# A change to a kernel

A Trainium2 kernel in raw Bass. Each change is traced through the code before it is run; then its result is given, and at the end why.

## The reference

~~~python
import numpy as np
import jax
import jax.numpy as jnp
def _softmax(x, axis=-1):
    return jax.nn.softmax(x, axis=axis)
def _gelu(x):
    return jax.nn.gelu(x, approximate=True)
def _silu(x):
    return jax.nn.silu(x)
def _sigmoid(x):
    return jax.nn.sigmoid(x)
def _layernorm(x, axis=-1, eps=1e-05):
    m = jnp.mean(x, axis=axis, keepdims=True)
    v = jnp.var(x, axis=axis, keepdims=True)
    return (x - m) / jnp.sqrt(v + eps)
def _scatter_add(tgt, idx, src, axis=0):
    return tgt.at[idx].add(src)
def _segment_sum(src, seg, n):
    return jax.ops.segment_sum(src, seg, n)
kernel_name = 'mk_gnn_resnorm_d2_gnn_r8_bb72da'
def setup_inputs(seed: int=0):
    np.random.seed(seed)
    _w = jnp.asarray
    def _rec_inputs():
        import jax
        import jax.numpy as jnp
        _gk = jax.random.key(seed)
        x = -0.0003713 + 1 * jax.random.normal(jax.random.fold_in(_gk, 1), (6250, 128), jnp.float32)
        src = jax.random.randint(jax.random.fold_in(_gk, 2), (200000,), 0, 6250, jnp.int32)
        dst = jax.random.randint(jax.random.fold_in(_gk, 3), (200000,), 0, 6250, jnp.int32)
        _o = jnp.argsort(dst, stable=True)
        src = src[_o]
        dst = dst[_o]
        edge_type_32 = jax.random.randint(jax.random.fold_in(_gk, 13), (200000,), 0, 32, jnp.int32)
        edge_weight = jax.random.uniform(jax.random.fold_in(_gk, 14), (200000,), jnp.float32, 0.0, 0.999998)
        edge_weight1 = jax.random.uniform(jax.random.fold_in(_gk, 15), (200000, 1), jnp.float32, 0.0, 0.999998)
        return (x, src, dst, edge_type_32, edge_weight, edge_weight1)
    x, src, dst, edge_type_32, edge_weight, edge_weight1 = _rec_inputs()
    def _L0_gnn_setup():
        import jax, jax.numpy as jnp
        import numpy as np
        EPS_WSUM = 1e-12
        EPS_NORM = 1e-12
        def _weighted_neighbor_mean(x, src, dst, w):
            msgs = x[dst] * w[:, None]
            num_nodes = x.shape[0]
            agg = jax.ops.segment_sum(msgs, src, num_segments=num_nodes)
            wsum = jax.ops.segment_sum(w, src, num_segments=num_nodes)
            return agg / jnp.maximum(wsum, EPS_WSUM)[:, None]
        def _sage_layer(x, src, dst, w, W, b):
            neigh = _weighted_neighbor_mean(x, src, dst, w)
            h = jnp.concatenate([x, neigh], axis=1)
            h = h @ W.T + b
            return jax.nn.relu(h)
        key = jax.random.key(seed)
        ks = jax.random.split(key, 8)
        N, E, D = (12500, 100000, 128)
        x = jax.random.normal(ks[0], (N, D), dtype=jnp.float32)
        edge_index = jax.random.randint(ks[1], (2, E), 0, N, dtype=jnp.int64)
        edge_weight = jax.random.uniform(ks[2], (E,), dtype=jnp.float32)
        W1 = jax.random.normal(ks[3], (D, 2 * D), dtype=jnp.float32) * (1.0 / np.sqrt(2 * D))
        b1 = jnp.zeros((D,), dtype=jnp.float32)
        W2 = jax.random.normal(ks[4], (D, 2 * D), dtype=jnp.float32) * (1.0 / np.sqrt(2 * D))
        b2 = jnp.zeros((D,), dtype=jnp.float32)
        return {'x': x, 'edge_index': edge_index, 'edge_weight': edge_weight, 'W1': W1, 'b1': b1, 'W2': W2, 'b2': b2}
    _L0_gnn_all = _L0_gnn_setup()
    _L0_gnn_in = {k: v for k, v in _L0_gnn_all.items() if k in ('W1', 'b1', 'W2', 'b2')}
    del _L0_gnn_all
    def _L1_gnn_setup():
        import jax, jax.numpy as jnp
        import numpy as np
        N_NODES = 6250
        N_EDGES = 62500
        IN_FEAT = 128
        OUT_FEAT = 128
        NUM_RELS = 32
        NUM_BASES = 8
        key = jax.random.key(seed)
        ks = jax.random.split(key, 8)
        h = jax.random.normal(ks[0], (N_NODES, IN_FEAT), dtype=jnp.float32)
        src = jax.random.randint(ks[1], (N_EDGES,), 0, N_NODES, dtype=jnp.int32)
        dst = jax.random.randint(ks[2], (N_EDGES,), 0, N_NODES, dtype=jnp.int32)
        etype = jax.random.randint(ks[3], (N_EDGES,), 0, NUM_RELS, dtype=jnp.int32)
        norm = jax.random.uniform(ks[4], (N_EDGES, 1), dtype=jnp.float32)
        weight = jax.random.normal(ks[5], (NUM_BASES, IN_FEAT, OUT_FEAT), dtype=jnp.float32) * 0.05
        w_comp = jax.random.normal(ks[6], (NUM_RELS, NUM_BASES), dtype=jnp.float32) * 0.3
        bias_param = jax.random.normal(ks[7], (OUT_FEAT,), dtype=jnp.float32) * 0.05
        return {'h': h, 'src': src, 'dst': dst, 'etype': etype, 'norm': norm, 'weight': weight, 'w_comp': w_comp, 'bias_param': bias_param}
    _L1_gnn_all = _L1_gnn_setup()
    _L1_gnn_in = {k: v for k, v in _L1_gnn_all.items() if k in ('weight', 'w_comp', 'bias_param')}
    del _L1_gnn_all
    return {'x': x, 'src': src, 'dst': dst, 'edge_type_32': edge_type_32, 'edge_weight': edge_weight, 'edge_weight1': edge_weight1, 'L0_gnn_W1': _L0_gnn_in['W1'], 'L0_gnn_b1': _L0_gnn_in['b1'], 'L0_gnn_W2': _L0_gnn_in['W2'], 'L0_gnn_b2': _L0_gnn_in['b2'], 'L1_gnn_weight': _L1_gnn_in['weight'], 'L1_gnn_w_comp': _L1_gnn_in['w_comp'], 'L1_gnn_bias_param': _L1_gnn_in['bias_param']}
def reference(x, src, dst, edge_type_32, edge_weight, edge_weight1, L0_gnn_W1, L0_gnn_b1, L0_gnn_W2, L0_gnn_b2, L1_gnn_weight, L1_gnn_w_comp, L1_gnn_bias_param):
    import jax
    import jax.numpy as jnp
    def _L0_gnn_ref(x, edge_index, edge_weight, W1, b1, W2, b2):
        import jax, jax.numpy as jnp
        import numpy as np
        EPS_WSUM = 1e-12
        EPS_NORM = 1e-12
        def _weighted_neighbor_mean(x, src, dst, w):
            msgs = x[dst] * w[:, None]
            num_nodes = x.shape[0]
            agg = jax.ops.segment_sum(msgs, src, num_segments=num_nodes)
            wsum = jax.ops.segment_sum(w, src, num_segments=num_nodes)
            return agg / jnp.maximum(wsum, EPS_WSUM)[:, None]
        def _sage_layer(x, src, dst, w, W, b):
            neigh = _weighted_neighbor_mean(x, src, dst, w)
            h = jnp.concatenate([x, neigh], axis=1)
            h = h @ W.T + b
            return jax.nn.relu(h)
        src = edge_index[0]
        dst = edge_index[1]
        h = _sage_layer(x, src, dst, edge_weight, W1, b1)
        h = _sage_layer(h, src, dst, edge_weight, W2, b2)
        norm = jnp.linalg.norm(h, axis=1, keepdims=True)
        return h / jnp.maximum(norm, EPS_NORM)
    def _L1_gnn_ref(h, src, dst, etype, norm, weight, w_comp, bias_param):
        import jax, jax.numpy as jnp
        import numpy as np
        N_NODES = 6250
        N_EDGES = 62500
        IN_FEAT = 128
        OUT_FEAT = 128
        NUM_RELS = 32
        NUM_BASES = 8
        hsrc = h[src]
        coef = w_comp[etype]
        msg = jnp.zeros((hsrc.shape[0], weight.shape[2]), dtype=h.dtype)
        for b in range(weight.shape[0]):
            msg = msg + hsrc @ weight[b] * coef[:, b][:, None]
        msg = msg * norm
        node_repr = jax.ops.segment_sum(msg, dst, num_segments=h.shape[0])
        node_repr = node_repr + bias_param
        return jax.nn.relu(node_repr)
    edge_index = jnp.stack([src, dst])
    x = _layernorm(x + _L0_gnn_ref(x, edge_index, edge_weight, L0_gnn_W1, L0_gnn_b1, L0_gnn_W2, L0_gnn_b2), axis=-1)
    x = _layernorm(x + _L1_gnn_ref(x, src, dst, edge_type_32, edge_weight1, L1_gnn_weight, L1_gnn_w_comp, L1_gnn_bias_param), axis=-1)
    return x
_drawn_inputs = setup_inputs
def setup_inputs(seed=0):
    import zlib
    import numpy as np
    out = dict(_drawn_inputs(seed))
    spreads = {'L0_gnn_b1': (0.0, 0.565), 'L0_gnn_b2': (0.0, 0.343)}
    factors = {'edge_weight': 5.58}
    for name, (base, spread) in spreads.items():
        noise = np.random.default_rng([zlib.crc32(name.encode()), seed]).standard_normal(out[name].shape)
        drawn = base * np.exp(spread * noise) if base else spread * noise
        out[name] = jnp.asarray(drawn.astype(out[name].dtype))
    for name, factor in factors.items():
        out[name] = (out[name] * factor).astype(out[name].dtype)
    return out
~~~

## The kernel

This version passes the check below. Parts that the changes do not touch are left out, as marked.

~~~python
import numpy as np
import concourse.bass as bass
from concourse import mybir
from contextlib import ExitStack
P = 128
N, E, D = 6250, 200000, 128
RELS, BASES = 32, 8
NBLK = -(-N // P)
NPAD = NBLK * P
NFULL = N // P
NREST = N - NFULL * P
HI = NPAD // P
TBLK = 13
TILES = 1568
WHOLE = E // P
# ... lines 16 to 23 left out
BATCH = 16
RING1 = 32
BY_ACT = 8
BY_POOL = 5
ON_DVE = BATCH - BY_POOL
ROW_GROUPS = [range(0, 5), range(5, 11), range(11, 18), range(18, 25)]
# ... lines 30 to 46 stand in the diff
SLOTS = CLASSES * CLASS_TILES * P
PAD_RUN = SLOTS // P // 2
WIDE = 42
WIDE_BASIS = BASES * WIDE
STEPS = (TILES - REGION) // STEP_TILES
# ... lines 52 to 56 left out
F32, I32, F16, BF16 = mybir.dt.float32, mybir.dt.int32, mybir.dt.float16, mybir.dt.bfloat16
# ... lines 58 to 63 left out
    at = first
# ... lines 65 to 68 left out
FIRST_SCATTER = NBLK + 26
# ... lines 70 to 72 left out
OUT_BLOCKS = 4
# ... lines 74 to 101 left out
    step, ring, b = EVENTS[n]
    return "kept" if in_both(b) and ring == "gathered" else "joined" if in_both(b) else "rectified"
def reused(n):
    step, ring, b = EVENTS[n]
    return b + RING_BLOCKS <= (NBLK - 1 if ring == "gathered" else LAST_S)
def wraps(n):
    step, ring, b = EVENTS[n]
# ... lines 109 to 122 left out
for step in range(STEPS):
# ... lines 124 to 132 left out
UNITS += [(step, "result", m) for step in range(STEPS, OUT_AT[-1] + 1) for m in range(len(OUT_AT)) if OUT_AT[m] == step]
UNIT = {u: n for n, u in enumerate(UNITS)}
TYPED = -(-REGION // P)
# ... lines 136 to 148 stand in the diff
    return (STEP_TILES * step + PARTS_OF_STEP[i][1]) // PAIR + wraps_to(step - 1, "gathered")
def added_wide(step, i):
    return PER * min(step, GROUPS) + i + 1 + wraps_to(step - 1, "sorted")
def added_after(step, ring):
    if ring == "gathered":
        return STEP_TILES // PAIR * (step + 1) + wraps_to(step, ring)
    return PER * groups_to(step) + wraps_to(step, ring)
# ... lines 156 to 161 left out
HALF, QUART = 8, 4
# ... lines 163 to 165 left out
def regular(nc, flag, x, src, dst, etype, w, w1, lin1, b1, lin2, b2, Wrel, wcomp, brel, out):
    with ExitStack() as ctx:
        def sb(name, shape, dt=F32):
            return ctx.enter_context(nc.sbuf_tensor(name, shape, dt))
# ... lines 170 to 188 left out
        ones = sb("ones", [P, P])
# ... lines 190 to 195 left out
        bad = sb("bad", [P, 13])
        WT_sb = sb("WT_sb", [P, 4, D])
        bcol = sb("bcol", [P, 3])
        rel_of = sb("rel_of", [P, 2])
        base_of = sb("base_of", [P, 2 * CLASSES])
        ones_h = sb("ones_h", [P, 2], BF16)
        Wr = sb("Wr", [P, BASES, D])
        wcd = sb("wcd", [P, 4, BASES])
        eps_ln = sb("eps_ln", [P, 1])
        zero = sb("zero", [P, 1])
        begun = sb("begun", [P, 4])
# ... lines 207 to 213 stand in the diff
        K1T, K2T = h1_flat[:, 0:NWIN], h1_flat[:, NWIN:2 * NWIN]
        WWT = cut(0, NWIN)
        S1 = cut(3136, RING1 * M1).rearrange("p (r m) -> p r m", m=M1)
# ... lines 217 to 248 left out
        RELT = [cut(19328, 512), h1_flat[:, 5632:6144]]
        ETB = [cut(20864 + j * 512, 512).bitcast(I32) for j in range(2)]
# ... lines 251 to 259 left out
        HR2 = [h1_flat[:, 3584 + j * 512:4096 + j * 512] for j in range(2)]
        HY2 = [h1_flat[:, 4608 + j * 512:5120 + j * 512] for j in range(2)]
        HR_SORTED, HR_MIXED = cut(20352, 512), cut(19840, 512)
        PLACE = XT[:, 5368:5368 + STEP_TILES * SPAN].rearrange("p (t j) -> p t j", j=SPAN)
        ETB2 = [XT[:, 5504 + j * 64:5568 + j * 64].bitcast(F16) for j in range(2)]
        RELT2 = [XT[:, 5632 + j * P:5760 + j * P] for j in range(2)]
        COEF = [XT[:, 5888 + j * 136:6024 + j * 136] for j in range(2)]
        SROW = [XT[:, 4432 + j * 256:4688 + j * 256].bitcast(F16) for j in range(2)]
        PLACE2 = XT[:, 4944:4944 + PER * WIDE].rearrange("p (t j) -> p t j", j=WIDE)
# ... lines 269 to 281 stand in the diff
        EDGE_OF_CLASS = cut(21937, CLASSES + 1)
        PADS = cut(20700, 4 * PAD_RUN).rearrange("p (t a) -> p t a", a=4)
# ... lines 284 to 292 stand in the diff
            return PS[:, b * 512 + off:b * 512 + off + n]
        s_pre = sem("areas_preset")
        s_iota = sem("iota_made")
# ... lines 296 to 319 left out
        s_flag = sem("flag_set")
# ... lines 321 to 366 left out
        s_rel = sem("relations_marked")
        s_etb = [sem(f"types_spread{j}") for j in range(2)]
        s_etb2 = [sem(f"sorted_types_spread{j}") for j in range(2)]
        s_apart = sem("relations_apart")
# ... lines 371 to 392 left out
        s_memb = sem("members_marked")
# ... lines 394 to 396 left out
        s_rankc = sem("ranks_kept")
# ... lines 398 to 401 left out
        s_sortt = sem("sorted_transposed")
# ... lines 403 to 426 left out
            at, nb, b = CHUNKS[c]
            return LEFT_KEPT if c >= KEPT_CHUNK else XT[:, at * P:(at + nb) * P]
        def messages_of(c):
# ... lines 430 to 435 stand in the diff
        def kept_part(b):
            return KEPT[:, (b - FIRST_G) * P:(b - FIRST_G + 1) * P]
        def product_at():
# ... lines 439 to 442 left out
        def _(sp):
            NATDi, NATD2i = NATD.bitcast(I32), NATD2.bitcast(I32)
            def natural(to, t, loaded):
                sp.dma_start(to[:, 0:12, :], blocks_of(t, 0, P)).then_inc(loaded, 16)
                sp.dma_start(to[0:TAIL, 12, :], tiles_of(t, 12 * P * P, TAIL, P)).then_inc(loaded, 16)
                sp.dma_start(to[TAIL:TAIL + 1, 12, 0:HALF_TILE], tiles_of(t, WHOLE * P, 1, HALF_TILE)).then_inc(loaded, 16)
# ... lines 449 to 451 left out
            sp.dma_start(NATDi[TAIL:TAIL + 1, 12, 0:HALF_TILE], tiles_of(dst, WHOLE * P, 1, HALF_TILE)).then_inc(s_natd, 16)
# ... lines 453 to 455 left out
            sp.dma_start(bass.AP(dst_d.tensor, 0, [[P, P], [P * P, 12], [1, P]]), NATD[:, 0:12, 0:P]).then_inc(s_dstd, 16)
            sp.dma_start(bass.AP(dst_d.tensor, 12 * P * P, [[P, TAIL], [1, P]]), NATD[0:TAIL, 12, 0:P]).then_inc(s_dstd, 16)
            sp.dma_start(bass.AP(dst_d.tensor, WHOLE * P, [[P, 1], [1, HALF_TILE]]), NATD[TAIL:TAIL + 1, 12, 0:HALF_TILE]).then_inc(s_dstd, 16)
            sp.wait_ge(s_rec, 2)
            sp.wait_ge(s_recw, 1)
            sp.dma_start(bass.AP(rec_d.tensor, 0, [[3 * P, P], [3 * P * P, 12], [1, 3 * P]]), REC[:, 0:12, :]).then_inc(s_recd, 16)
            sp.dma_start(bass.AP(rec_d.tensor, 3 * 12 * P * P, [[3 * P, TAIL], [1, 3 * P]]), REC[0:TAIL, 12, :]).then_inc(s_recd, 16)
            sp.dma_start(bass.AP(rec_d.tensor, 3 * WHOLE * P, [[3 * P, 1], [1, 3 * HALF_TILE]]), REC[TAIL:TAIL + 1, 12, 0:3 * HALF_TILE]).then_inc(s_recd, 16)
            sp.dma_start(NATD2i[:, 0:12, :], blocks_of(dst, P, P)).then_inc(s_nat2, 16)
            sp.dma_start(NATD2i[0:TAIL - 1, 12, :], tiles_of(dst, P + 12 * P * P, TAIL - 1, P)).then_inc(s_nat2, 16)
            sp.dma_start(NATD2i[TAIL - 1:TAIL, 12, 0:HALF_TILE], tiles_of(dst, WHOLE * P, 1, HALF_TILE)).then_inc(s_nat2, 16)
# ... lines 467 to 471 left out
            for k in range(4):
                sp.dma_start(wcd[k * RELS:(k + 1) * RELS, k, :], wcomp).then_inc(s_small, 16)
# ... lines 474 to 500 left out
            def types_spread(s):
# ... lines 502 to 506 left out
                if s >= 2:
                    sp.wait_ge(s_rel, marked_to(s - 2))
                if s < GROUPS:
                    first = group_of(s) * PER * P
                    for c in range(PER):
                        sp.dma_start(ETB2[s % 2][c * RELS:(c + 1) * RELS, :], bass.AP(srel_d.tensor, first + c * P, [[0, RELS], [1, P]])).then_inc(s_etb2[s % 2], 16)
                for t in range(4):
# ... lines 514 to 520 stand in the diff
                if i >= 2:
                    sp.wait_ge(s_st2, i - 1)
                sp.dma_start(SROW[i % 2], bass.AP(srow_d.tensor, group_of(i) * PER * P, [[0, P], [1, PER * P]])).then_inc(s_srow[i % 2], 16)
            def stored(m):
# ... lines 525 to 566 left out
        def _(pool):
# ... lines 568 to 621 left out
            nc.gpsimd.iota(EDGE_OF_CLASS, [[CLASS_BLOCKS * P, CLASSES + 1]], base=0, channel_multiplier=0, allow_small_or_imprecise_dtypes=True).then_inc(s_sortc, 1)
            nc.gpsimd.iota(SPILL, [[P, REGION]], base=SLOTS, channel_multiplier=1, allow_small_or_imprecise_dtypes=True).then_inc(s_sortc, 1)
            pool.wait_ge(s_sortc, 5)
            nc.gpsimd.memset(PADS[:, :, 1:2], FAR).then_inc(s_sortc, 1)
            nc.gpsimd.affine_select(out=LATER, in_=LATER, compare_op=ALU.is_gt, fill=0.0, base=0,
                                    pattern=[[1, REGION]], channel_multiplier=-1).then_inc(s_sortc, 1)
# ... lines 628 to 646 left out
            pool.wait_ge(s_scat, 16 * REGION)
# ... lines 648 to 669 left out
        def _(act):
# ... lines 671 to 694 left out
            def tiles(k):
# ... lines 696 to 702 left out
            def weighted(n, q):
                if q == 0:
                    act.wait_ge(s_hot, n + 1)
                for i in (range(0, 4), range(4, BY_ACT))[q]:
                    v, r = n * BATCH + i, n % 2 * BATCH + i
                    nc.scalar.activation(S1[:, r, :], S1[:, r, :], ACT.Copy, scale=WWT[:, v:v + 1]).then_inc(s_wa, 1)
# ... lines 709 to 730 left out
            for a, t in enumerate((SRC, LOC, ET, NORM)):
# ... lines 732 to 736 left out
                nc.scalar.activation(R4[:, :, a], t[:, 0:REGION], ACT.Copy).then_inc(s_r4, 1)
# ... lines 738 to 740 left out
            for h in PARTS:
                n = min(P, REGION - h * P)
                nc.scalar.activation(TOTALS[0:n, :, h], bank(7, CLASSES, 256 + h * CLASSES)[0:n, :], ACT.Copy).then_inc(s_totc, 1)
            for c, (at, nb, b) in enumerate(CHUNKS):
                n = nb * P
                act.wait_ge(s_hT, c + 1)
                nc.scalar.activation(XT[:, cols(at, nb)], bank(7, n), ACT.Relu, bias=bcol[:, 0:1]).then_inc(s_h1T, 1)
# ... lines 748 to 756 left out
            def hidden(c):
# ... lines 758 to 761 left out
                nc.scalar.activation(HR[h][:, 0:n], bank(turned_bank(c), n), ACT.Relu, bias=bcol[:, 2:3]).then_inc(s_relu, 1)
            def squares(c):
# ... lines 764 to 766 left out
                for j in range(nb):
                    nc.scalar.activation(SQ[:, j * P:(j + 1) * P], bank(b, P, j * P), ACT.Square, accum_out=st[:, h, 0, j:j + 1]).then_inc(s_sq, 1)
                act.wait_ge(s_sq, at + nb)
                nc.scalar.activation(st[:, h, 1, 0:nb], st[:, h, 0, 0:nb], ACT.Sqrt).then_inc(s_nrm, 1)
            def deviation(c):
                nb, h = CHUNKS[c][1], c % 2
                act.wait_ge(s_var, c + 1)
                nc.scalar.activation(st[:, h, 3, 0:nb], mv[:, h, 0:nb, 1], ACT.Sqrt, bias=eps_ln[:, 0:1]).then_inc(s_std, 1)
# ... lines 775 to 806 left out
                if p == 2:
                    sorted_copied()
            nch = len(CHUNKS)
# ... lines 810 to 825 stand in the diff
                act.wait_ge(s_coef, s + 1)
                if s >= 2:
                    act.wait_ge(s_c, 2 * (s - 1))
                    act.wait_ge(s_c2, PER * groups_to(s - 2))
                n = (STEP_TILES + (PER if s < GROUPS else 0)) * BASES
# ... lines 831 to 842 left out
            def block_taken(n):
# ... lines 844 to 847 left out
                else:
# ... lines 849 to 853 left out
                    to = messages_of(c)[:, b % OUT_BLOCKS * P:(b % OUT_BLOCKS + 1) * P]
                    if consumed(n) == "joined":
                        act.wait_ge(s_join, b - FIRST_G + 1)
                        nc.scalar.activation(to, kept_part(b), ACT.Relu, bias=bcol[:, 1:2]).then_inc(s_act, 1)
                    else:
                        nc.scalar.activation(to, product_at(), ACT.Relu, bias=bcol[:, 1:2]).then_inc(s_act, 1)
# ... lines 860 to 864 left out
            def rooted(m):
# ... lines 866 to 868 left out
                nc.scalar.activation(st[:, h, 3, 0:nb], mv[:, h, 0:nb, 1], ACT.Sqrt, bias=eps_ln[:, 0:1]).then_inc(s_std, 1)
# ... lines 870 to 895 left out
        def _(pe):
            pe.wait_ge(s_const, 4)
            pe.wait_ge(s_ident, 2)
            for k in range(TBLK):
                pe.wait_ge(s_diag, k + 1)
                nc.tensor.matmul(bank(k // 4, P, k % 4 * P), ones[:], DIAG[:, k, :], start=True, stop=True).then_inc(s_heads, 1)
# ... lines 902 to 961 left out
            def weight_sums(c):
# ... lines 963 to 970 left out
                nc.tensor.matmul(bank(7, nb * P), ones[:], ACC[p % 2][:, off:off + nb * P], start=True, stop=True).then_inc(s_rs, 1)
            def linear(l, c):
# ... lines 973 to 975 left out
                to = 7
                if l:
                    to = turned_bank(c)
# ... lines 979 to 986 left out
                nc.tensor.matmul(bank(to, n), WT_sb[:, 2 * l + 1, :], NT[c % 2][:, 0:n], start=False, stop=True).then_inc(s_hT, 1)
            def turned(l, c):
# ... lines 989 to 991 left out
                else:
                    pe.wait_ge(s_h1T, c + 1)
                for j in range(nb):
# ... lines 995 to 1013 stand in the diff
                                                start=False, stop=(h == PARTS[-1]))
                last.then_inc(s_rank, 1)
            def sorted_transposed():
                pe.wait_ge(s_locn, 1)
                pe.wait_ge(s_sorted, 16)
                pe.wait_ge(s_y, PASS_CHUNKS[3][0])
                few = ident[0:GROUPS, 0:GROUPS]
                for c in range(PER):
# ... lines 1022 to 1028 stand in the diff
                    for k in range(NBLK):
                        n = (l * 4 + p) * NBLK + k
                        pe.wait_ge(s_ld[n % 4], 16 * (n // 4 + 1))
                        if k == 0 and l * 4 + p >= 2:
                            done = sum(len(PASS_CHUNKS[j % 4]) for j in range(l * 4 + p - 1))
# ... lines 1034 to 1039 left out
                        if l == 0 and p == 1 and k == 0:
                            pe.wait_ge(s_rankc, CLASSES)
# ... lines 1042 to 1069 left out
            def coefficients(s):
                pe.wait_ge(s_rel, marked_to(s))
# ... lines 1072 to 1140 left out
            def block_multiplied(n):
                step, ring, b = EVENTS[n]
                pe.wait_ge(s_addg if ring == "gathered" else s_adds, added_after(step, ring))
                pe.wait_ge(s_coefc, min(step + 4, STEPS))
# ... lines 1145 to 1203 left out
        def _(dve):
            n_chain = [0]
            def link(ins):
                n_chain[0] += 1
                ins.then_inc(s_dve, 1)
                dve.wait_ge(s_dve, n_chain[0])
            nc.vector.memset(ones[:], 1.0).then_inc(s_const, 1)
            nc.vector.memset(ones_h[:], 1.0).then_inc(s_const, 1)
# ... lines 1212 to 1235 left out
            def rows_found(g):
                ks = slice(ROW_GROUPS[g][0], ROW_GROUPS[g][-1] + 1)
                if ROW_GROUPS[g][0] >= BY_SIGN:
                    dve.wait_ge(s_sign, ks.stop - BY_SIGN)
# ... lines 1240 to 1242 left out
                nc.vector.tensor_copy(idx1[:, ks], cnt[:, 1, ks]).then_inc(s_idx1, 1)
            def offsets_found(g):
                ks = slice(ROW_GROUPS[g][0], ROW_GROUPS[g][-1] + 1)
# ... lines 1246 to 1251 left out
                nc.vector.tensor_copy(idx2[:, ks], cnt[:, 3, ks]).then_inc(s_idx2, 1)
# ... lines 1253 to 1275 left out
            def keys(k):
# ... lines 1277 to 1279 left out
                nc.vector.tensor_scalar(KEY[:, k % 2, :], GR[:, k % 3, 0, :], vwin[:, 2, k:k + 1], None, ALU.subtract).then_inc(s_keys, 1)
# ... lines 1281 to 1294 left out
            def batch(n):
# ... lines 1296 to 1298 left out
                part, whole, rest = slice(first, first + ON_DVE), slice(first, first + BATCH), slice(first + BY_ACT, first + ON_DVE)
# ... lines 1300 to 1342 left out
            def classes():
                dve.wait_ge(s_r4, 4)
                dve.wait_ge(s_sortc, 7)
                link(nc.vector.tensor_copy(LATER_h, LATER))
# ... lines 1347 to 1357 stand in the diff
                link(nc.vector.tensor_scalar(OVER, OVER, float(CLASS_TILES * P), None, ALU.is_ge, ALU.add, accum_out=bad[:, 5:6]))
                link(nc.vector.tensor_tensor(SPILT, OVER, SPILL, ALU.mult))
# ... lines 1360 to 1366 stand in the diff
                nc.vector.tensor_tensor(SLOT, POS, SPILT, ALU.add).then_inc(s_pos, 1)
            def wide_places():
                link(nc.vector.tensor_copy(rel_of[:, 0:1].bitcast(I32), NODE[:, 0:1]))
                link(nc.vector.tensor_scalar(rel_of[:, 0:1].bitcast(I32), rel_of[:, 0:1].bitcast(I32), RELS - 1, None, ALU.bitwise_and))
                link(nc.vector.tensor_copy(rel_of[:, 1:2], rel_of[:, 0:1].bitcast(I32)))
                link(nc.vector.tensor_scalar(rel_of[:, 0:1], rel_of[:, 1:2], -1.0, None, ALU.mult))
                link(nc.vector.tensor_scalar(base_of[:, 0:CLASSES - 1], iota[:, 1:CLASSES], float(ROUNDS_SORTED), None, ALU.mult))
                link(nc.vector.tensor_scalar(base_of[:, CLASSES:2 * CLASSES - 1], base_of[:, 0:CLASSES - 1], NODE[:, 0:1], None, ALU.is_le, ALU.add,
# ... lines 1375 to 1390 left out
                link(nc.vector.tensor_scalar(junk, flat, float(WIDE), None, ALU.is_ge, ALU.add, accum_out=bad[0:GROUPS, 7:8]))
                link(nc.vector.tensor_scalar(junk, flat, FAR - N, None, ALU.is_ge, ALU.add, accum_out=bad[0:GROUPS, 10:11]))
                heads = SORTED_of[:, :, 0, 1]
                link(nc.vector.tensor_scalar(junk[:, 0:PER], heads, begun[0:GROUPS, 2:3], None, ALU.is_lt, ALU.add, accum_out=bad[0:GROUPS, 8:9]))
                link(nc.vector.tensor_scalar(junk[:, 0:PER], heads, begun[0:GROUPS, 3:4], None, ALU.is_gt, ALU.add, accum_out=bad[0:GROUPS, 9:10]))
                link(nc.vector.tensor_scalar(junk[:, 0:PER], heads, FAR - N, None, ALU.is_ge, ALU.add, accum_out=bad[0:GROUPS, 11:12]))
                link(nc.vector.tensor_reduce(bad[:, 12:13], bad[:, 0:10], AX, ALU.add))
# ... lines 1398 to 1404 stand in the diff
            sorting = {(0, 30): classes, (0, 34): members, (0, 43): lambda: ranks(0), (0, 45): lambda: ranks(1), (0, 47): lambda: ranks(2),
                       (1, 17): overfull, (1, 19): placed, (1, 21): slots}
            def stats(h, nb, count, to, by_act=False):
                for j in range(nb):
                    link(nc.vector.bn_stats(bn[:, h, j, :], to[:, j * P:(j + 1) * P]))
# ... lines 1410 to 1435 left out
            def split(c):
# ... lines 1437 to 1439 left out
                nc.vector.tensor_tensor(left, in_blocks(made_in(c), nb), XS[:, at:at + nb, 0, :], ALU.subtract).then_inc(s_left, 1)
                dve.wait_ge(s_mid, c + 1)
                nc.vector.tensor_tensor(LOW[:, at:at + nb, :], left, XS[:, at:at + nb, 1, :], ALU.subtract).then_inc(s_low, 1)
# ... lines 1443 to 1478 left out
            def places_marked(s):
                if s:
                    dve.wait_ge(s_c, 2 * s)
                nc.vector.tensor_tensor(PLACE, numbers(STEP_TILES, SPAN), spread(of_step(LOC, s), STEP_TILES, SPAN), ALU.is_equal).then_inc(s_marked, 1)
            def places_scaled(s):
                dve.wait_ge(s_marked, s + 1)
                nc.vector.tensor_tensor(PLACE, PLACE, spread(of_step(NORM, s), STEP_TILES, SPAN), ALU.mult).then_inc(s_place, 1)
            def matrix(s, i):
# ... lines 1487 to 1492 left out
                ks, n = slice(first, end), end - first
                coef = COEF[s % 2][:, 0:STEP_TILES * BASES].rearrange("p (t b) -> p t b", b=BASES)
                nc.vector.tensor_tensor(C[s % 2][:, ks, :, :], coef[:, ks, :].unsqueeze(3).to_broadcast([P, n, BASES, SPAN]),
                                        PLACE[:, ks, :].unsqueeze(2).to_broadcast([P, n, BASES, SPAN]), ALU.mult).then_inc(s_c, 1)
# ... lines 1497 to 1546 left out
            def wrapped(n):
                step, ring, b = EVENTS[n]
                before = [m for m in events_in(step) if m < n and EVENTS[m][1] == ring and wraps(m)]
                if ring == "gathered":
                    dve.wait_ge(s_addg, added_after(step - 1, ring) + STEP_TILES // PAIR + len(before))
# ... lines 1552 to 1687 left out
        self.tiles = up((E + self.bins * (P - 1)) // P, RING)
# ... lines 1689 to 1696 left out
def general(nc, flag, x, src, dst, etype, w, w1, lin1, b1, lin2, b2, Wrel, wcomp, brel, out):
    with ExitStack() as ctx:
        def sb(name, shape, dt=F32):
            return ctx.enter_context(nc.sbuf_tensor("general_" + name, shape, dt))
        def sem(name):
            return ctx.enter_context(nc.semaphore("general_" + name))
# ... lines 1703 to 1722 left out
        ones = sb("ones", [P, P], F16)
# ... lines 1724 to 1749 left out
        bias = sb("bias", [1, 2, D])
# ... lines 1751 to 1779 left out
        def bank(b, n=512, off=0):
            return PS[:, b * 512 + off:b * 512 + off + n]
# ... lines 1782 to 1848 left out
        def _(sp):
            with irregular(sp):
# ... lines 1851 to 1864 left out
                sp.dma_start(bias[:, 0, :], b1.rearrange("(a c) -> a c", a=1)).then_inc(s_small, 16)
                sp.dma_start(bias[:, 1, :], b2.rearrange("(a c) -> a c", a=1)).then_inc(s_small, 16)
                sp.dma_start(Wr[:], Wrel.rearrange("b i o -> i b o")).then_inc(s_small, 16)
                for k in range(QUART):
                    sp.dma_start(wcd[k * RELS:(k + 1) * RELS, k, :], wcomp).then_inc(s_small, 16)
# ... lines 1870 to 1952 left out
        def _(act):
            with irregular(act):
                words = (((raw[:, DST, :], locs[:, 0, :], rawf[:, WT, :], locs[:, 0, :]),
                          (raw[:, SRC, :], raw[:, DST, :], rawf[:, WT1, :], raw[:, ET, :])))
                def deviations(i, d, number):
# ... lines 1958 to 1963 left out
                    nc.scalar.activation(stats[:, STD, :], stats[:, DEVIATION, :], ACT.Sqrt, bias=eps_ln[:, 0:1], scale=1.0 / D).then_inc(d["root"], 1)
                def fill(s):
                    d = srt[s]
                    def step(i):
                        for h in range(2):
                            if due(i * (HALF * 16)):
                                act.wait_ge(d["scat"][h], i * (HALF * 16))
                            for wd, a in enumerate(words[s]):
                                to = (rringf if wd else rring)[:, h * HALF:(h + 1) * HALF, wd]
                                nc.scalar.activation(to, a[:, bass.ds(i * RING + h * HALF, HALF)], ACT.Copy).then_inc(d["rec"], 1)
# ... lines 1974 to 1984 left out
                for l in range(2):
# ... lines 1986 to 1988 left out
                    else:
                        for q in range(4):
                            act.wait_ge(lay[0]["gath"][q], SORTS[0].tiles // 4 * 16)
                            act.wait_ge(lay[0]["sel"][q], T0[1])
                    def step(i, own):
                        for q in range(4):
                            ks = slice(q * QUART, (q + 1) * QUART)
# ... lines 1996 to 1998 left out
                            nc.scalar.activation(idx[:, ks], S[0][:, frm, 0], ACT.Copy).then_inc(d["idx"][q], 1)
                            if due(i * QUART + T0[l]):
                                act.wait_ge(d["sel"][q], i * QUART + T0[l])
                            nc.scalar.activation(rringf[:, ks, 1:3], Sf[0][:, frm, 1:3], ACT.Copy).then_inc(d["rec"][q], 1)
# ... lines 2003 to 2017 left out
                    def step(i, ahead):
# ... lines 2019 to 2022 left out
                        if l == 0:
                            nc.scalar.activation(Hi, Hi, ACT.Relu).then_inc(d["stored"], 1)
                        else:
                            nc.scalar.activation(Hi, Hi, ACT.Relu).then_inc(d["relu"], 1)
# ... lines 2027 to 2038 left out
                for q in range(4):
                    act.wait_ge(lay[1]["gath"][q], SORTS[0].tiles // 4 * 16)
# ... lines 2041 to 2073 left out
                def relu(i):
                    if due(i):
                        act.wait_ge(d["tr"], i)
                    nc.scalar.activation(relu2, reprT[:, bass.ds(i * (SEPT * P), SEPT * P)], ACT.Relu, bias=brel_c[:, 0:1]).then_inc(d["nst"], 1)
# ... lines 2078 to 2084 left out
        def _(pe):
            with irregular(pe):
# ... lines 2087 to 2090 left out
                def count(s, rhs, number):
                    pe.wait_ge(srt[s]["count_oh"], number)
                    nc.tensor.matmul(bank(s, SORTS[s].cells), ones[:], rhs[:, 0:SORTS[s].cells], start=False, stop=True, skip_group_check=True).then_inc(srt[s]["counted"], 1)
                def windows(s):
                    st = SORTS[s]
                    pe.wait_ge(srt[s]["marks"], 1)
                    for c in range(up(st.tiles, 512) // 512):
                        n = min(512, st.tiles - c * 512)
                        for j in range(st.chunks):
                            nc.tensor.matmul(bank(2 + c, n), ones[:], mark[j][:, c * 512:c * 512 + n], start=(j == 0), stop=(j == st.chunks - 1)).then_inc(srt[s]["marked"], 1)
# ... lines 2101 to 2250 left out
        def _(dve):
            with irregular(dve):
                n_chain = [0]
                def link(ins):
                    n_chain[0] += 1
                    ins.then_inc(s_dve, 1)
                    dve.wait_ge(s_dve, n_chain[0])
# ... lines 2258 to 2269 left out
                nc.vector.memset(ones[:], 1.0).then_inc(s_ones, 1)
# ... lines 2271 to 2293 left out
                def starts(s):
                    st, d, L = SORTS[s], srt[s], SORTS[s].lanes
                    tiles, incl, ones_r, first = (tot[:, j, 0:st.bins] for j in range(4))
# ... lines 2297 to 2349 left out
                def ranking(s, beside, between):
# ... lines 2351 to 2354 left out
                    def step(i):
                        for h in range(2):
# ... lines 2357 to 2377 left out
                            if s == 0:
                                nc.vector.scalar_tensor_tensor(here, posi[:, 1, :], float(st.tiles), posi[:, 2, :], ALU.mult, ALU.add).then_inc(d["idx"], 1)
# ... lines 2380 to 2473 left out
                                nc.vector.tensor_tensor(a, a, sums(t), ALU.add).then_inc(d["add"][q], 1)
# ... lines 2475 to 2535 left out
                def matrix(i, q):
                    ks = slice(q * QUART, (q + 1) * QUART)
# ... lines 2538 to 2555 left out
                        nc.vector.tensor_tensor(a, a, bank(6 + t // HALF, DWIN, t % HALF * DWIN), ALU.add).then_inc(d["add"][q], 1)
# ... lines 2557 to 2584 left out
def build(nc, *tensors):
    with ExitStack() as ctx:
        flag = ctx.enter_context(nc.sbuf_tensor("flag", [1, 1], I32))
# ... lines 2588 to 2606 left out
~~~

## The check

Each version is built for the chip and then run in the instruction-level simulator with its race detector on. The run must end, and the outputs must be finite and agree with the reference within bounds. A version can fail by a data race, a semaphore race, a deadlock, NaN or inf, wrong values, a read of memory that it has not written, or a refusal by the build. The simulator fills memory that was never written with NaN and refuses most reads of bytes that still belong to an earlier tile.

## Change 1, to the kernel above

~~~diff
--- before.py
+++ after.py
@@ -30,17 +30,17 @@
 BY_SIGN = ROW_GROUPS[2][0]
 PAIR = 2
 SPAN = 13
-STEP_TILES = 10
+STEP_TILES = 8
 PARTS_OF_STEP = [(0, 4), (4, STEP_TILES)]
 HELD_STEPS = 3
 HELD_UNITS = 2 * HELD_STEPS
-RECENT_UNITS = 4
+RECENT_UNITS = 5
 HELD = HELD_STEPS * STEP_TILES
 BASIS = BASES * SPAN
-REGION = 428
+REGION = 480
 CLASSES = 7
 CLASS_BLOCKS = NBLK // CLASSES
-CLASS_TILES = 64
+CLASS_TILES = 72
 PER = 4
 ROUNDS_SORTED = CLASS_TILES // PER
 GROUPS = CLASSES * ROUNDS_SORTED
@@ -136,13 +136,16 @@
 def copies_to(k):
     return 2 * k + min(k, TYPED)
 def scatter_after(t):
-    return FIRST_SCATTER + t * 2 // 3
+    return FIRST_SCATTER + t * 3 // 5
 def rows_until(half):
     return sum(PARTS_OF_STEP[n % 2][1] - PARTS_OF_STEP[n % 2][0] for n in range(half % HELD_UNITS, half + 1, HELD_UNITS))
+def types_loaded(step):
+    tiles = [range(REGION + n * STEP_TILES, REGION + (n + 1) * STEP_TILES) for n in range(step % 2, step + 1, 2)]
+    return sum(min(4, len([t for t in ts if t < WHOLE])) + (WHOLE in ts) for ts in tiles)
 def groups_to(step):
     return min(step + 1, GROUPS)
 def marked_to(step):
-    return 2 * (step + 1) + groups_to(step)
+    return step + 1 + groups_to(step)
 def wraps_to(step, ring):
     return events_to(step, lambda n: EVENTS[n][1] == ring and wraps(n))
 def added_tiles(step, i):
@@ -207,7 +210,7 @@
         st = sb("st", [P, 2, 8, 4])
         bn = sb("bn", [P, 2, 4, 6])
         mv = sb("mv", [P, 2, 4, 2])
-        arena = sb("arena", [P, 24700])
+        arena = sb("arena", [P, 24640])
         def cut(at, n):
             return arena[:, at:at + n]
         h1_flat = H1[:].rearrange("p a b -> p (a b)")
@@ -269,13 +272,15 @@
         KEPT = XT[:, 5112:5112 + (LAST_S - FIRST_G + 1) * P]
         RANK = h1_flat[:, 1664:1664 + CLASSES * REGION].rearrange("p (k t) -> p k t", t=REGION)
         GE = h1_flat[:, 1664:1664 + (CLASSES + 1) * REGION // 2].bitcast(BF16).rearrange("p (k t) -> p k t", t=REGION)
-        MEMB = h1_flat[:, 4672:4672 + CLASSES * REGION // 2].bitcast(BF16).rearrange("p (k t) -> p k t", t=REGION)
+        MEMB_PARTS = [range(0, 4), range(4, CLASSES)]
+        MEMB = [h1_flat[:, 5024:5024 + 4 * REGION // 2].bitcast(BF16).rearrange("p (k t) -> p k t", t=REGION),
+                cut(23888, (CLASSES - 4) * REGION // 2).bitcast(BF16).rearrange("p (k t) -> p k t", t=REGION)]
         OVER, SPILT, POS = (cut(17280 + j * REGION, REGION) for j in range(3))
         R4 = cut(21952, 4 * REGION).rearrange("p (t a) -> p t a", a=4)
         LATER = cut(19840, REGION)
         SLOT = cut(19840, REGION).bitcast(I32)
-        LATER_h = cut(20480, REGION // 2).bitcast(BF16)
-        SPILL = cut(16832, REGION)
+        LATER_h = cut(20440, REGION // 2).bitcast(BF16)
+        SPILL = cut(16800, REGION)
         SORTED = cut(19840, PER * P * 4)[0:GROUPS, :]
         SORTED_of = SORTED.rearrange("p (c e a) -> p c e a", c=PER, a=4)
         NODE = cut(21888, NBLK)
@@ -284,9 +289,9 @@
         SRCN = cut(21952, PER * P // 2).bitcast(F16)[0:GROUPS, :]
         LOC2, NORM2 = (cut(22208 + j * GROUPS * PER, GROUPS * PER).rearrange("p (q c) -> p q c", c=PER) for j in range(2))
         RELN = cut(22208 + 2 * GROUPS * PER, PER * P // 2).bitcast(F16)[0:GROUPS, :]
-        TABLE2 = cut(16832, GROUPS * PER)[0:1, :].bitcast(I32)
+        TABLE2 = cut(23888, GROUPS * PER)[0:1, :].bitcast(I32)
         PARTS = range(TYPED)
-        TOTALS = cut(23664, 14).bitcast(BF16)[:, 0:CLASSES * TYPED].rearrange("p (k h) -> p k h", h=TYPED)
+        TOTALS = cut(23872, 14).bitcast(BF16)[:, 0:CLASSES * TYPED].rearrange("p (k h) -> p k h", h=TYPED)
         LOCN = cut(12928, PER * P)[0:GROUPS, :].rearrange("p (c e) -> p c e", c=PER)
         PS = ctx.enter_context(nc.psum_tensor("PS", [P, 8 * 512], F32))
         def bank(b, n=512, off=0):
@@ -430,6 +435,9 @@
             if OUT_CHUNKS[c][0] > LAST_S:
                 return HR2[c % 2]
             return HR_MIXED if sum(OUT_CHUNKS[c]) > LAST_S + 1 else HR_SORTED
+        def members_of(j):
+            part = 0 if j in MEMB_PARTS[0] else 1
+            return MEMB[part][:, j - MEMB_PARTS[part][0], :]
         def ring_block(ring, b):
             at = b % RING_BLOCKS * P
             return (SUMS_G if ring == "gathered" else SUMS_S)[:, :, at:at + P]
@@ -514,7 +522,8 @@
                     to = ETB[s % 2][t * RELS:(t + 1) * RELS, :].rearrange("r (q e) -> r q e", e=P)
                     tile = REGION + s * STEP_TILES + t
                     n = len([q for q in range(4) if t + 4 * q < STEP_TILES and tile + 4 * q < WHOLE])
-                    sp.dma_start(to[:, 0:n, :], bass.AP(etype.tensor, tile * P, [[0, RELS], [4 * P, n], [1, P]])).then_inc(s_etb[s % 2], 16)
+                    if n:
+                        sp.dma_start(to[:, 0:n, :], bass.AP(etype.tensor, tile * P, [[0, RELS], [4 * P, n], [1, P]])).then_inc(s_etb[s % 2], 16)
                     if t + 4 * n < STEP_TILES and tile + 4 * n == WHOLE:
                         sp.dma_start(to[:, n, 0:HALF_TILE], bass.AP(etype.tensor, WHOLE * P, [[0, RELS], [1, HALF_TILE]])).then_inc(s_etb[s % 2], 16)
             def source_rows_spread(i):
@@ -810,16 +819,14 @@
             def relations(s):
                 if s >= 2:
                     act.wait_ge(s_coef, s - 1)
-                full, last = STEP_TILES // 4 * P, STEP_TILES % 4 * RELS
-                act.wait_ge(s_etb[s % 2], 64 * (s // 2 + 1) + (16 if s == STEPS - 1 else 0))
+                full = STEP_TILES // 4 * P
+                act.wait_ge(s_etb[s % 2], 16 * types_loaded(s))
                 nc.scalar.activation(RELT[s % 2][:, 0:full], ETB[s % 2][:, 0:full], ACT.Square, bias=rel_of[:, 0:1]).then_inc(s_apart, 1)
-                nc.scalar.activation(RELT[s % 2][0:last, full:full + P], ETB[s % 2][0:last, full:full + P], ACT.Square, bias=rel_of[0:last, 0:1]).then_inc(s_apart, 1)
                 if s < GROUPS:
                     act.wait_ge(s_etb2[s % 2], 16 * PER * (s // 2 + 1))
                     nc.scalar.activation(RELT2[s % 2], ETB2[s % 2], ACT.Square, bias=rel_of[:, 0:1]).then_inc(s_apart, 1)
                 act.wait_ge(s_apart, marked_to(s))
                 nc.scalar.activation(RELT[s % 2][:, 0:full], RELT[s % 2][:, 0:full], ACT.Relu, scale=-1.0, bias=ones[:, 0:1]).then_inc(s_rel, 1)
-                nc.scalar.activation(RELT[s % 2][0:last, full:full + P], RELT[s % 2][0:last, full:full + P], ACT.Relu, scale=-1.0, bias=ones[0:last, 0:1]).then_inc(s_rel, 1)
                 if s < GROUPS:
                     nc.scalar.activation(RELT2[s % 2], RELT2[s % 2], ACT.Relu, scale=-1.0, bias=ones[:, 0:1]).then_inc(s_rel, 1)
             def coefficients_copied(s):
@@ -995,19 +1002,19 @@
                     last = nc.tensor.transpose(bank(b, P, j * P), HR[c % 2][:, j * P:(j + 1) * P] if l else XT[:, cols(at + j, 1)], ident[:])
                 last.then_inc(s_node, 1)
             def members_ranked():
-                pe.wait_ge(s_memb, 1)
+                pe.wait_ge(s_memb, len(MEMB_PARTS))
                 pe.wait_ge(s_xtc, TBLK)
                 for j in range(CLASSES):
                     for h in PARTS:
                         n = min(P, REGION - h * P)
-                        last = nc.tensor.matmul(bank(7, 1, 256 + h * CLASSES + j)[0:n, :], MEMB[:, j, h * P:h * P + n], ones_h[:, 0:1], start=True, stop=True)
+                        last = nc.tensor.matmul(bank(7, 1, 256 + h * CLASSES + j)[0:n, :], members_of(j)[:, h * P:h * P + n], ones_h[:, 0:1], start=True, stop=True)
                 last.then_inc(s_tot, 1)
             def columns_ranked(r):
                 pe.wait_ge(s_totc, len(PARTS))
                 if r:
                     pe.wait_ge(s_rankc, 3 * r)
                 for i, j in enumerate(range(3 * r, min(3 * r + 3, CLASSES))):
-                    nc.tensor.matmul(bank(4 + i, REGION), LATER_h[:, 0:P], MEMB[:, j, :], start=True, stop=False)
+                    nc.tensor.matmul(bank(4 + i, REGION), LATER_h[:, 0:P], members_of(j), start=True, stop=False)
                     for h in PARTS:
                         n, left = min(P, REGION - h * P), REGION - h * P
                         last = nc.tensor.matmul(bank(4 + i, left, h * P), TOTALS[0:n, j, h:h + 1].to_broadcast([n, P]), LATER_h[0:n, 0:left],
@@ -1022,7 +1029,7 @@
                     nc.tensor.transpose(bank(7, GROUPS, c * GROUPS), LOCN[:, c, :], few)
                     nc.tensor.transpose(bank(0, GROUPS, c * GROUPS), SORTED_of[:, c, :, 3], few)
                     nc.tensor.matmul(bank(1, GROUPS, c * GROUPS)[0:1, :], SORTED_of[:, c, 0, 1:2], few, start=True, stop=True)
-                nc.tensor.matmul(bank(7, 1, 500), ones[:], bad[:, 12:13], start=True, stop=True).then_inc(s_sortt, 1)
+                nc.tensor.matmul(bank(7, 1, 508), ones[:], bad[:, 12:13], start=True, stop=True).then_inc(s_sortt, 1)
             for l in range(2):
                 for p, (at, sizes, bank0) in enumerate(PASSES):
                     before = (l, p - 1) if p else (l - 1, 3)
@@ -1347,11 +1354,12 @@
                 link(nc.vector.tensor_tensor(GE, R4[:, :, 0].unsqueeze(1).to_broadcast([P, CLASSES + 1, REGION]),
                                              EDGE_OF_CLASS.unsqueeze(2).to_broadcast([P, CLASSES + 1, REGION]), ALU.is_ge))
             def members():
-                nc.vector.tensor_tensor(MEMB, GE[:, 0:CLASSES, :], GE[:, 1:CLASSES + 1, :], ALU.subtract).then_inc(s_memb, 1)
+                for part, ks in enumerate(MEMB_PARTS):
+                    nc.vector.tensor_tensor(MEMB[part], GE[:, ks[0]:ks[-1] + 1, :], GE[:, ks[0] + 1:ks[-1] + 2, :], ALU.subtract).then_inc(s_memb, 1)
             def ranks(r):
                 dve.wait_ge(s_rank, r + 1)
                 for i, j in enumerate(range(3 * r, min(3 * r + 3, CLASSES))):
-                    nc.vector.tensor_tensor(RANK[:, j, :], bank(4 + i, REGION), MEMB[:, j, :], ALU.mult).then_inc(s_rankc, 1)
+                    nc.vector.tensor_tensor(RANK[:, j, :], bank(4 + i, REGION), members_of(j), ALU.mult).then_inc(s_rankc, 1)
             def overfull():
                 dve.wait_ge(s_rankc, CLASSES)
                 link(nc.vector.tensor_reduce(OVER, RANK.rearrange("p k t -> p t k"), AX, ALU.add))
@@ -1360,7 +1368,7 @@
                 link(nc.vector.tensor_scalar(OVER, OVER, -1.0, 1.0, ALU.mult, ALU.add))
             def placed():
                 for j in range(CLASSES):
-                    link(nc.vector.scalar_tensor_tensor(RANK[:, j, :], MEMB[:, j, :], float(j * CLASS_TILES * P), RANK[:, j, :], ALU.mult, ALU.add))
+                    link(nc.vector.scalar_tensor_tensor(RANK[:, j, :], members_of(j), float(j * CLASS_TILES * P), RANK[:, j, :], ALU.mult, ALU.add))
             def slots():
                 link(nc.vector.tensor_reduce(POS, RANK.rearrange("p k t -> p t k"), AX, ALU.add))
                 link(nc.vector.tensor_tensor(POS, POS, OVER, ALU.mult))
@@ -1398,7 +1406,7 @@
                 link(nc.vector.tensor_tensor(bad[:, 12:13], bad[:, 12:13], bad[:, 10:11], ALU.subtract))
                 nc.vector.tensor_tensor(bad[:, 12:13], bad[:, 12:13], bad[:, 11:12], ALU.subtract).then_inc(s_locn, 1)
                 dve.wait_ge(s_sortt, 1)
-                nc.vector.tensor_scalar(flag[:], bank(7, 1, 500)[0:1, :], 1.0, None, ALU.min).then_inc(s_flag, 1)
+                nc.vector.tensor_scalar(flag[:], bank(7, 1, 508)[0:1, :], 1.0, None, ALU.min).then_inc(s_flag, 1)
                 n = GROUPS * PER
                 link(nc.vector.tensor_copy(TABLE2.rearrange("p (q c) -> p q c", c=PER), bank(1, n)[0:1, :].rearrange("p (c q) -> p q c", c=PER)))
                 nc.vector.tensor_scalar(TABLE2, TABLE2, RING_NODES - 1, None, ALU.bitwise_and).then_inc(s_tab2, 1)
~~~

### Trace

1. The hunks, in order.
- Constants: STEP_TILES 8, RECENT_UNITS 5, REGION 480, CLASS_TILES 72.
- Helpers: `scatter_after` slope 3/5, new `types_loaded`, and `marked_to` drops from two marks per step to one.
- `arena` shrinks to 24640 words.
- `MEMB` becomes two pieces. LATER_h, SPILL, TABLE2 and TOTALS move.
- `members_of` is added.
- The type-loading DMA gains `if n:`.
- `relations` loses the partial-column pair and waits on `types_loaded`.
- PE and DVE read through `members_of`. `s_memb` is now raised twice.
- The flag scalar moves from column 500 to 508 of bank 7.

2. Derived numbers. STEPS = (1568-480)/8 = 136 exactly. ROUNDS_SORTED = 18 and GROUPS = 126, which is at most 128 partitions and below STEPS. SLOTS = 7*72*128 = 64512 and PAD_RUN = 252, exact. TYPED = ceil(480/128) = 4. PARTS_OF_STEP is (0,4),(4,8), so the quotient in `added_tiles` is (8s+4)/2 and (8s+8)/2, both whole. HELD is 24.

3. Arena words, high end. R4 covers 21952 to 21952+1920 = 23872. TOTALS needs 7*4 = 28 bf16 = 14 words, 23872 to 23886. MEMB[1] holds 3*240 = 720 words, 23888 to 24608, inside 24640. TABLE2 is 504 words, 23888 to 24392. LOC2 and NORM2 cover 22208 to 23216, and RELN ends at 23472. All printed cuts fit.

4. Arena words, middle. LATER ends at 20320. LATER_h covers 20440 to 20680, and PADS covers 20700 to 21708. NODE starts at 21888 and has 49 words to 21937, where EDGE_OF_CLASS takes 8 to 21945, below R4. SPILL covers 16800 to 17280, where OVER begins. POS ends at 18720. Other owners of 16800..16832, of 18564..18720 and of 23888..24608 in the same phases, if there are any, are in left-out lines, so nothing printed shows a clash there.

5. `H1` views. RANK covers 1664 to 1664+3360 = 5024. MEMB[0] is 4*240 = 960 words, 5024 to 5984, lower than the old end of 6170. GE ends at 1664+1920 = 3584. Does writing MEMB destroy GE before it is read? The ranges are disjoint. RANK does overlay GE, but `ranks` first waits `s_rank`, which PE raises only after `s_memb` >= 2, so both subtractions have finished reading GE.

6. Member slices. Part 0 reads GE 0:4 and 1:5, and part 1 reads 4:7 and 5:8, with GE holding 8 planes. `members_of(4)` returns part 1 index 0, and `members_of(6)` index 2. Each class plane is therefore written before PE and DVE read it. Matmul operands are bf16 as before. `bank(4 + i, REGION)` is 480 fp32 columns, within the 512 that the Trainium skill's PSUM page allows one matmul. For h = 3, n = 96 and left = 96, ending at column 480. TOTALS values are at most 128, so bf16 holds them exactly.

7. Does TABLE2 on top of MEMB[1] race? PE's last member read precedes `s_rank`. DVE's last is in `placed` at (1,19), and every operation there is passed through `link`. TABLE2 is written in `wide_places`, which waits `s_sortt`. Sorting and the scatter of slots precede that, so the order closes.

8. Bank 7. The four transposes of LOCN end at column 3*126+126 = 504, so the old column 500 would have been inside them. Column 508 lies outside, and producer and reader both use 508 under `s_sortt`. Banks 0 and 1 also stop at 504.

9. Type loads, first steps. Step 0 covers tiles 480..487. Each t from 0 to 3 has q = 0,1, so n = 2 and four DMAs fill columns 0:256 on all 128 partitions. Step 1 fills the other buffer. `full` = 2*128 = 256, so the Square reads only written bytes. A middle step, 60, makes `types_loaded` = 31*4 = 124, wait 1984, matching 31 loads of four.

10. Type loads, last step. s = 135 covers 1560..1567, with WHOLE = 1562. t = 0: n = 1, and 1564 is not WHOLE. t = 1: n = 1. t = 2: n = 0, skipped, then the half tile loads. t = 3: neither. That is three DMAs. `types_loaded` adds min(4,2)+1 = 3, for 67*4+3 = 271, wait 4336. The counts agree. Stale columns in ETB hold older types from step 133: written and finite. Tiles past the edges were stale in that way before too (1563 onward at t = 1..3); the masking of their norms is left out.

11. Could a later load fill an earlier count? SP issues step s only after `s_rel >= marked_to(s-2)`, and the mark of s-2 follows its wait on `s_etb`. Each threshold is therefore the sum of everything issued on that semaphore.

12. Marks. `relations` raises `s_apart` and `s_rel` once for the step and once more while s < 126. `marked_to(125)` = 252 and `marked_to(130)` = 131+126 = 257, both equal to the increments. PE waits the same function. COEF needs (8+4)*8 = 96 of 136 words. PLACE needs 104 words from 5368, ending at 5472 before ETB2 at 5504.

13. Class capacity. Region edges are 61440. A full class of 896 nodes expects about 8808, deviation about 87, against 9216, a margin of 4.7 deviations. The old margin was 7854 against 8192, 4.1 deviations. Tile spans stay near 28 nodes against WIDE 42. Overflow goes to the `bad` count.

14. Kept blocks. Edge 61440 falls near node 1920 = block 15.0, so blocks 14 and 15 are shared. KEPT from 5112 to PLACE at 5368 has room for two. The definitions of FIRST_G and LAST_S are left out, so this stays an estimate.

15. Scatter pacing. The last t = 479 gives 287 plus FIRST_SCATTER 75 = 362, below the 392 block visits of both layers. `slots` runs at (1,21), visit 70, before 75. The effect of RECENT_UNITS 5 lies in left-out scheduling lines, and it remains below HELD_UNITS 6.

16. Weighing. No printed line gives a certain fault. The riskiest new access is MEMB[1] at 23888..24608 with TABLE2 over it, closed by `s_rank`, the links in `placed` and the wait on `s_sortt`. The remaining doubt is a race with hidden arena tenants. The forecast is a pass.

Verdict before the run: it passes the check (chance of passing: 73 in 100).

### Result

The version passed the check.

## Why change 1 passed

A near version gave wrong values:

~~~text
output 0 (6250, 128): relative error 2.047e-02 (under 2e-2 is asked for); farthest at (1675, 59): 2.4536244869232178 for -0.2290012687444687
~~~

From that version to this one:

~~~diff
--- before.py
+++ after.py
@@ -1030,5 +1030,5 @@
                     nc.tensor.transpose(bank(0, GROUPS, c * GROUPS), SORTED_of[:, c, :, 3], few)
                     nc.tensor.matmul(bank(1, GROUPS, c * GROUPS)[0:1, :], SORTED_of[:, c, 0, 1:2], few, start=True, stop=True)
-                nc.tensor.matmul(bank(7, 1, 500), ones[:], bad[:, 12:13], start=True, stop=True).then_inc(s_sortt, 1)
+                nc.tensor.matmul(bank(7, 1, 508), ones[:], bad[:, 12:13], start=True, stop=True).then_inc(s_sortt, 1)
             for l in range(2):
                 for p, (at, sizes, bank0) in enumerate(PASSES):
@@ -1407,5 +1407,5 @@
                 nc.vector.tensor_tensor(bad[:, 12:13], bad[:, 12:13], bad[:, 11:12], ALU.subtract).then_inc(s_locn, 1)
                 dve.wait_ge(s_sortt, 1)
-                nc.vector.tensor_scalar(flag[:], bank(7, 1, 500)[0:1, :], 1.0, None, ALU.min).then_inc(s_flag, 1)
+                nc.vector.tensor_scalar(flag[:], bank(7, 1, 508)[0:1, :], 1.0, None, ALU.min).then_inc(s_flag, 1)
                 n = GROUPS * PER
                 link(nc.vector.tensor_copy(TABLE2.rearrange("p (q c) -> p q c", c=PER), bank(1, n)[0:1, :].rearrange("p (c q) -> p q c", c=PER)))
~~~

The riskiest place is bank 7 in `sorted_transposed`. `GROUPS` rises from 7*16 = 112 to 7*18 = 126. The four transposes `bank(7, GROUPS, c * GROUPS)` therefore fill columns 0 to 503, where before they stopped at 447. The total of `bad` comes after them on the same engine, now `nc.tensor.matmul(bank(7, 1, 508), ones[:], bad[:, 12:13], ...)`. Column 508 is free, and DVE reads `bank(7, 1, 508)` after `s_sortt`.

The near version kept 500 in both places. Column 500 is c = 3, q = 122 (378 + 122). The Trainium skill's PSUM page says that a `first_mm` matmul overwrites what it addresses and that PE writes land in issue order. The offsets of one sorted tile thus became the `bad` total, likely 0, while the flag itself stayed right. Nothing raced, so the run ended with finite values. Up to 128 edges went to the wrong node, which fits an error of 2.047e-02, just over 2e-2. If group order is slot order, that tile is number 59 of the last class, at destination nodes of roughly 1690. This is an estimate that lies near the reported row 1675. At 112 groups, column 500 was free. The deciding rule, disjoint live columns, follows from the code's own numbers.

On a chip. No chip run of this version is shown, and a pass in the simulator leaves that open.

The trace in hindsight. The forecast was right. Step 8 decided it: it recounted 3*126+126 = 504 and placed the old column 500 inside the transposes. One detail in step 10 is false: "1563 onward at t=1..3" for the earlier code. There the last step began at 428 + 113*10 = 1558, so tile 1566 sat at t = 0 and tile 1567 at t = 1. The counts of step 10 for the new code hold (271 loads, wait 4336). The pass settles the open doubts of step 4 (hidden arena owners), step 14 (`FIRST_G`, `LAST_S` not printed) and step 15 (scheduling lines not printed) for the simulator only. Step 7 leaned partly on unprinted sorting lines.

To carry over. When a group count grows, recompute the last PSUM column of every strip sized by it, and check each scalar parked at a fixed column of the same bank in both its writer and its reader.
